# A change to a kernel

A Trainium2 kernel in Tile for eight cores. Each change is traced through the code before it is run; then its result is given, and at the end why.

## The reference

~~~python
import numpy as np
import jax
import jax.numpy as jnp
def _softmax(x, axis=-1):
    return jax.nn.softmax(x, axis=axis)
def _gelu(x):
    return jax.nn.gelu(x, approximate=True)
def _silu(x):
    return jax.nn.silu(x)
def _sigmoid(x):
    return jax.nn.sigmoid(x)
def _layernorm(x, axis=-1, eps=1e-05):
    m = jnp.mean(x, axis=axis, keepdims=True)
    v = jnp.var(x, axis=axis, keepdims=True)
    return (x - m) / jnp.sqrt(v + eps)
def _scatter_add(tgt, idx, src, axis=0):
    return tgt.at[idx].add(src)
def _segment_sum(src, seg, n):
    return jax.ops.segment_sum(src, seg, n)
kernel_name = 'mk_prb_d1_jaxref_r8_2b400a'
def setup_float32(seed: int=0):
    np.random.seed(seed)
    _w = jnp.asarray
    def _L0_attn_setup():
        import jax, jax.numpy as jnp
        import numpy as np
        B, S, D, H, F = (4, 1024, 128, 16, 64)
        DK = D // H
        EPS = 1e-06
        def _heads(x, W, b):
            y = jnp.einsum('bsd,de->bse', x, W) + b
            return y.reshape(x.shape[0], x.shape[1], H, DK).transpose(0, 2, 1, 3)
        key = jax.random.key(0)
        ks = jax.random.split(key, 6)
        scale = 1.0 / np.sqrt(D)
        x = jax.random.normal(ks[0], (B, S, D), dtype=jnp.float32)
        Wq = jax.random.normal(ks[1], (D, D), dtype=jnp.float32) * scale
        Wk = jax.random.normal(ks[2], (D, D), dtype=jnp.float32) * scale
        Wv = jax.random.normal(ks[3], (D, D), dtype=jnp.float32) * scale
        Wo = jax.random.normal(ks[4], (D, D), dtype=jnp.float32) * scale
        rw = jax.random.normal(ks[5], (H, DK, F), dtype=jnp.float32) / np.sqrt(DK)
        zb = jnp.zeros((D,), dtype=jnp.float32)
        return {'x': x, 'Wq': Wq, 'bq': zb, 'Wk': Wk, 'bk': zb, 'Wv': Wv, 'bv': zb, 'Wo': Wo, 'bo': zb, 'rw': rw}
    _L0_attn_in = _L0_attn_setup()
    def _L0_ffn_setup():
        import jax, jax.numpy as jnp
        import numpy as np
        E, H, I = (8, 128, 512)
        B, S = (4, 256)
        key = jax.random.key(0)
        k0, k1, k2, k3 = jax.random.split(key, 4)
        s = 0.02
        return {'hidden_states': jax.random.normal(k0, (B, S, H), dtype=jnp.float32), 'w1': jax.random.normal(k1, (E, H, I), dtype=jnp.float32) * s, 'b1': jnp.zeros((E, I), dtype=jnp.float32), 'w2': jax.random.normal(k2, (E, I, H), dtype=jnp.float32) * s, 'b2': jnp.zeros((E, H), dtype=jnp.float32), 'wr': jax.random.normal(k3, (H, E), dtype=jnp.float32) * s, 'br': jnp.zeros((E,), dtype=jnp.float32)}
    _L0_ffn_in = _L0_ffn_setup()
    _d = {'L0_attn_x': _L0_attn_in['x'], 'L0_attn_Wq': _L0_attn_in['Wq'], 'L0_attn_bq': _L0_attn_in['bq'], 'L0_attn_Wk': _L0_attn_in['Wk'], 'L0_attn_bk': _L0_attn_in['bk'], 'L0_attn_Wv': _L0_attn_in['Wv'], 'L0_attn_bv': _L0_attn_in['bv'], 'L0_attn_Wo': _L0_attn_in['Wo'], 'L0_attn_bo': _L0_attn_in['bo'], 'L0_attn_rw': _L0_attn_in['rw'], 'L0_ffn_w1': _L0_ffn_in['w1'], 'L0_ffn_b1': _L0_ffn_in['b1'], 'L0_ffn_w2': _L0_ffn_in['w2'], 'L0_ffn_b2': _L0_ffn_in['b2'], 'L0_ffn_wr': _L0_ffn_in['wr'], 'L0_ffn_br': _L0_ffn_in['br']}
    _x0 = _d['L0_attn_x']
    _d['L0_attn_x'] = jax.random.normal(jax.random.fold_in(jax.random.key(0), 1), (16, 256, 128), dtype=_x0.dtype)
    del _x0
    return _d
def reference_float32(L0_attn_x, L0_attn_Wq, L0_attn_bq, L0_attn_Wk, L0_attn_bk, L0_attn_Wv, L0_attn_bv, L0_attn_Wo, L0_attn_bo, L0_attn_rw, L0_ffn_w1, L0_ffn_b1, L0_ffn_w2, L0_ffn_b2, L0_ffn_wr, L0_ffn_br):
    def _L0_attn_ref(x, Wq, bq, Wk, bk, Wv, bv, Wo, bo, rw):
        import jax, jax.numpy as jnp
        import numpy as np
        B, S, D, H, F = (4, 1024, 128, 16, 64)
        DK = D // H
        EPS = 1e-06
        def _heads(x, W, b):
            y = jnp.einsum('bsd,de->bse', x, W) + b
            return y.reshape(x.shape[0], x.shape[1], H, DK).transpose(0, 2, 1, 3)
        q = _heads(x, Wq, bq)
        k = _heads(x, Wk, bk)
        v = _heads(x, Wv, bv)
        qp = jax.nn.relu(jnp.einsum('bhsd,hdf->bhsf', q, rw)) + EPS
        kp = jax.nn.relu(jnp.einsum('bhsd,hdf->bhsf', k, rw)) + EPS
        kv = jnp.einsum('bhsf,bhsd->bhfd', kp, v)
        qkv = jnp.einsum('bhsf,bhfd->bhsd', qp, kv)
        norm = jnp.einsum('bhsf,bhf->bhs', qp, kp.sum(axis=2))
        out = qkv / (norm[..., None] + EPS)
        out = out.transpose(0, 2, 1, 3).reshape(x.shape[0], x.shape[1], D)
        return jnp.einsum('bsd,de->bse', out, Wo) + bo
    def _L0_ffn_ref(hidden_states, w1, b1, w2, b2, wr, br):
        import jax, jax.numpy as jnp
        import numpy as np
        E, H, I = (8, 128, 512)
        B, S = (4, 256)
        b, s, h = hidden_states.shape
        x = hidden_states.reshape(-1, h)
        logits = x @ wr + br
        probs = jax.nn.softmax(logits, axis=-1)
        top_p, top_i = jax.lax.top_k(probs, 2)
        gate = top_p[:, 0] / (top_p[:, 0] + top_p[:, 1])
        top1 = top_i[:, 0]
        out = jnp.zeros_like(x)
        n_experts = w1.shape[0]
        for e in range(n_experts):
            hmid = jax.nn.gelu(x @ w1[e] + b1[e], approximate=False)
            hout = hmid @ w2[e] + b2[e]
            mask = top1 == e
            out = out + jnp.where(mask[:, None], hout * gate[:, None], 0.0)
        return out.reshape(b, s, h)
    x = L0_attn_x
    xn = _layernorm(x, axis=-1)
    x = x + _L0_attn_ref(xn, L0_attn_Wq, L0_attn_bq, L0_attn_Wk, L0_attn_bk, L0_attn_Wv, L0_attn_bv, L0_attn_Wo, L0_attn_bo, L0_attn_rw) + _L0_ffn_ref(xn, L0_ffn_w1, L0_ffn_b1, L0_ffn_w2, L0_ffn_b2, L0_ffn_wr, L0_ffn_br)
    return x
_drawn_inputs = setup_float32
def setup_float32(seed=0):
    import zlib
    import numpy as np
    out = dict(_drawn_inputs(seed))
    spreads = {'L0_attn_bq': (0.0, 0.8),
     'L0_attn_bk': (0.0, 0.8),
     'L0_attn_bv': (0.0, 0.1),
     'L0_attn_bo': (0.0, 0.1),
     'L0_ffn_b1': (0.0, 0.636),
     'L0_ffn_b2': (0.0, 0.1),
     'L0_ffn_br': (0.0, 0.1)}
    factors = {}
    for name, (base, spread) in spreads.items():
        noise = np.random.default_rng([zlib.crc32(name.encode()), seed]).standard_normal(out[name].shape)
        drawn = base * np.exp(spread * noise) if base else spread * noise
        out[name] = jnp.asarray(drawn.astype(out[name].dtype))
    for name, factor in factors.items():
        out[name] = (out[name] * factor).astype(out[name].dtype)
    return out
def setup_inputs():
    return {k: jnp.asarray(v).astype(jnp.bfloat16) for k, v in setup_float32(0).items()}
def reference(**inputs):
    out = reference_float32(**{k: v.astype(jnp.float32) for k, v in inputs.items()})
    return jax.tree.map(lambda v: v.astype(jnp.bfloat16), out)
~~~

## The kernel

This version passes the check below.

~~~python
import concourse.bass as bass
import concourse.tile as tile
from concourse import mybir
from concourse.libnrt import ArmIdentity, get_dma_mask_from_physical
F32 = mybir.dt.float32
F16 = mybir.dt.float16
BF = mybir.dt.bfloat16
I32 = mybir.dt.int32
U16 = mybir.dt.uint16
ACTF = mybir.ActivationFunctionType
OP = mybir.AluOpType
AX = mybir.AxisListType
PE, ACT, DVE = mybir.EngineType.PE, mybir.EngineType.Activation, mybir.EngineType.DVE
POOL, SP = mybir.EngineType.Pool, mybir.EngineType.SP
EPS = 1e-6
def input_shard_spec():
    return {"L0_attn_x": (("core_a", "core_b", "hbm"), None, None)}
def kernel(tc, ins, outs):
    nc = tc.nc
    x = ins["L0_attn_x"]
    out = outs[0]
    phys_of = {ArmIdentity(k, n=128).logical: ArmIdentity(k, n=128).pa for k in range(128)}
    with (
        tc.tile_pool(name="w", bufs=1) as wp,
        tc.tile_pool(name="ps", bufs=8, space=bass.MemoryType.PSUM) as pp,
    ):
        def sb(shape, dt, name):
            return wp.tile(shape, dt, name=name)
        def mm(shape=(128, 512), dt=F32, name="mm"):
            return pp.tile(list(shape), dt, name=name, tag="mm")
        order = tc.manual_schedule(engines={PE, ACT, DVE, POOL, SP})
        order.__enter__()
        xs = sb([128, 4, 128], BF, "xs")
        wr = sb([128, 8], BF, "wr")
        rwl = sb([128, 64], BF, "rwl")
        brb = sb([128, 8], BF, "brb")
        bqk = sb([128, 2], BF, "bqk")
        brow = sb([128, 256], BF, "brow")
        b1p = sb([128, 512], BF, "b1p")
        b2p = sb([128, 128], BF, "b2p")
        w1 = sb([128, 8, 512], BF, "w1")
        w2 = sb([128, 8, 512], BF, "w2")
        W = {k: sb([128, 128], BF, k) for k in ("Wk", "Wq", "Wv", "Wo")}
        def ldw(k):
            nc.sync.dma_start(out=W[k][:], in_=ins["L0_attn_" + k][:, :])
        nc.sync.dma_start(out=xs[:].rearrange("p (b j) d -> p b (j d)", b=2), in_=x.rearrange("b (p j) d -> p b (j d)", p=128))
        with nc.allow_non_contiguous_dma(reason="small"):
            nc.scalar.dma_start(out=wr[:], in_=ins["L0_ffn_wr"][:, :])
            nc.scalar.dma_start(out=brb[:], in_=ins["L0_ffn_br"].rearrange("(o d) -> o d", o=1).to_broadcast([128, 8]))
            ldw("Wk")
            nc.sync.dma_start(out=rwl[:], in_=ins["L0_attn_rw"].rearrange("h k f -> (h k) f"))
            nc.sync.dma_start(out=bqk[:, 1:2], in_=ins["L0_attn_bk"].rearrange("(p o) -> p o", o=1))
            ldw("Wq")
            ldw("Wv")
            nc.sync.dma_start(out=bqk[:, 0:1], in_=ins["L0_attn_bq"].rearrange("(p o) -> p o", o=1))
        for g in range(2):
            nc.sync.dma_start(out=w1[:, g * 4:g * 4 + 4, :], in_=ins["L0_ffn_w1"][g * 4:g * 4 + 4].rearrange("e k i -> k e i"))
        ldw("Wo")
        for g in range(2):
            nc.sync.dma_start(out=w2[:, g * 4:g * 4 + 4, :].rearrange("p e (c d) -> p e c d", c=4), in_=ins["L0_ffn_w2"][g * 4:g * 4 + 4].rearrange("e (p c) d -> p e c d", p=128))
        w1v = w1[:].rearrange("k e (p c) -> k e c p", c=4)
        w2v = w2[:].rearrange("p e (c d) -> p e c d", c=4)
        b1v = b1p[:].rearrange("k (p c) -> k c p", c=4)
        ones = sb([128, 512], BF, "ones")
        nc.vector.memset(ones[:], 1.0)
        epst = sb([128, 1], F32, "epst")
        nc.vector.memset(epst[:], 1e-5)
        ltp = sb([128, 4, 128], BF, "ltp")
        nc.vector.memset(ltp[:], 0.0)
        epsm = sb([128, 128], BF, "epsm")
        nc.vector.memset(epsm[:], EPS)
        vaug = sb([128, 4, 16, 9], BF, "vaug")
        nc.vector.memset(vaug[:].rearrange("p c h d -> p (c h) d")[:, :, 8:9], 1.0)
        nc.vector.memset(brow[:], 0.0)
        nc.vector.memset(b1p[:], 0.0)
        nc.vector.memset(b2p[:], 0.0)
        cm = sb([128, 128], BF, "cm")
        nc.gpsimd.memset(cm[:], -1.0 / 128)
        ident = sb([128, 128], BF, "ident")
        nc.gpsimd.memset(ident[:], 1.0)
        nc.gpsimd.affine_select(out=ident[:], in_=ident[:], pattern=[[-1, 128]], compare_op=OP.is_equal, fill=0.0, base=0, channel_multiplier=1)
        nc.gpsimd.affine_select(out=cm[:], in_=cm[:], pattern=[[-1, 128]], compare_op=OP.not_equal, fill=127.0 / 128, base=0, channel_multiplier=1)
        ec = sb([128, 9], F32, "ec")
        nc.gpsimd.iota(ec[:], pattern=[[1, 9]], base=0, channel_multiplier=0, allow_small_or_imprecise_dtypes=True)
        tri = sb([128, 128], BF, "tri")
        nc.gpsimd.memset(tri[:], 1.0)
        nc.gpsimd.affine_select(out=tri[:], in_=tri[:], pattern=[[1, 128]], compare_op=OP.is_gt, fill=0.0, base=0, channel_multiplier=-1)
        hm = sb([128, 16], BF, "hm")
        nc.gpsimd.memset(hm[:], 1.0)
        nc.gpsimd.affine_select(out=hm[:], in_=hm[:], pattern=[[-8, 16]], compare_op=OP.is_ge, fill=0.0, base=0, channel_multiplier=1)
        nc.gpsimd.affine_select(out=hm[:], in_=hm[:], pattern=[[8, 16]], compare_op=OP.is_ge, fill=0.0, base=7, channel_multiplier=-1)
        BD = sb([128, 16, 64], BF, "BD")
        nc.gpsimd.tensor_tensor(out=BD[:], in0=rwl[:].unsqueeze(1).to_broadcast([128, 16, 64]), in1=hm[:].unsqueeze(2).to_broadcast([128, 16, 64]), op=OP.mult)
        bd = BD[:].rearrange("p h f -> p (h f)")
        iot = sb([128, 512], F16, "iot")
        nc.gpsimd.iota(iot[:], pattern=[[1, 512]], base=0, channel_multiplier=0, allow_small_or_imprecise_dtypes=True)
        sel0 = sb([128, 128], BF, "sel0")
        nc.gpsimd.memset(sel0[:], 1.0)
        nc.gpsimd.affine_select(out=sel0[:], in_=sel0[:], pattern=[[0, 128]], compare_op=OP.is_equal, fill=0.0, base=0, channel_multiplier=1)
        nc.gpsimd.dma_start(out=brow[0:1, 0:128], in_=ins["L0_attn_bv"].rearrange("(o d) -> o d", o=1))
        for k in (0, 32):
            nc.gpsimd.dma_start(out=b1p[k:k + 8, :], in_=ins["L0_ffn_b1"][:, :])
        m2 = sb([128, 2], F32, "m2")
        nc.gpsimd.memset(m2[:], 1.0)
        nc.gpsimd.affine_select(out=m2[:, 0:1], in_=m2[:, 0:1], pattern=[[0, 1]], compare_op=OP.is_gt, fill=0.0, base=64, channel_multiplier=-1)
        nc.gpsimd.affine_select(out=m2[:, 1:2], in_=m2[:, 1:2], pattern=[[0, 1]], compare_op=OP.is_ge, fill=0.0, base=-64, channel_multiplier=1)
        nc.gpsimd.dma_start(out=brow[0:1, 128:256], in_=ins["L0_attn_bo"].rearrange("(o d) -> o d", o=1))
        for k in (0, 32):
            nc.gpsimd.dma_start(out=b2p[k:k + 8, :], in_=ins["L0_ffn_b2"][:, :])
        nc.gpsimd.tensor_scalar(out=b1p[32:64, :], in0=b1p[32:64, :], scalar1=-1.0, scalar2=None, op0=OP.mult)
        junk = mm()
        for i in range(24):
            nc.tensor.matmul(junk[:, 0:128], lhsT=ones[:, 0:128], rhs=ones[:, 0:128], start=True, stop=True)
        lp = mm((128, 5, 8))
        nc.tensor.matmul(lp[:, 4, :], lhsT=cm[:], rhs=wr[:], start=True, stop=True)
        wh = sb([128, 8], BF, "wh")
        wl = sb([128, 8], BF, "wl")
        nc.scalar.activation(out=wh[:], in_=lp[:, 4, :], func=ACTF.Copy)
        xTp = mm(dt=BF)
        for c in range(4):
            nc.tensor.transpose(xTp[:, c * 128:(c + 1) * 128], xs[:, c, :], ident[:])
        xT = sb([128, 512], BF, "xT")
        nc.scalar.activation(out=xT[:], in_=xTp[:], func=ACTF.Copy)
        st = sb([128, 4, 6], F32, "st")
        mv = sb([128, 4, 2], F32, "mv")
        for c in range(4):
            nc.vector.bn_stats(out=st[:, c, :], in_=xs[:, c, :])
        nc.vector.tensor_tensor(out=wl[:], in0=lp[:, 4, :], in1=wh[:], op=OP.subtract)
        for c in range(4):
            nc.vector.bn_aggr(out=mv[:, c, :], in_=st[:, c, :])
        rstd = sb([128, 4], F32, "rstd")
        nc.scalar.activation(out=rstd[:], in_=mv[:, :, 1], func=ACTF.Sqrt, bias=epst[:, 0:1])
        dum = sb([128, 1], F32, "dum")
        nc.scalar.activation(out=dum[:], in_=epst[:], func=ACTF.Gelu)
        nc.vector.reciprocal(out=rstd[:], in_=rstd[:])
        lq = mm((128, 4, 8))
        for c in range(4):
            nc.tensor.matmul(lq[:, c, :], lhsT=xT[:, c * 128:(c + 1) * 128], rhs=wh[:], start=True, stop=False)
            nc.tensor.matmul(lq[:, c, :], lhsT=xT[:, c * 128:(c + 1) * 128], rhs=wl[:], start=False, stop=True)
        xn = sb([128, 4, 128], BF, "xn")
        xnTp = mm(dt=BF)
        def norm(c):
            nc.vector.tensor_scalar(out=xn[:, c, :], in0=xs[:, c, :], scalar1=mv[:, c, 0:1], scalar2=rstd[:, c:c + 1], op0=OP.subtract, op1=OP.mult)
            nc.tensor.transpose(xnTp[:, c * 128:(c + 1) * 128], xn[:, c, :], ident[:])
        L = sb([128, 4, 8], F32, "L")
        norm(0)
        nc.vector.tensor_tensor(out=L[:], in0=lq[:], in1=rstd[:].unsqueeze(2).to_broadcast([128, 4, 8]), op=OP.mult)
        norm(1)
        nc.vector.tensor_tensor(out=L[:], in0=L[:], in1=brb[:].unsqueeze(1).to_broadcast([128, 4, 8]), op=OP.add)
        m8 = sb([128, 4, 8], F32, "m8")
        ix = sb([128, 4, 8], U16, "ix")
        norm(2)
        for c in range(4):
            nc.vector.max(out=m8[:, c, :], in_=L[:, c, :])
        norm(3)
        for c in range(4):
            nc.vector.max_index(out=ix[:, c, :], in_max=m8[:, c, :], in_values=L[:, c, :])
        M = sb([128, 4, 8], BF, "M")
        nc.vector.tensor_tensor(out=ltp[:, :, 0:8], in0=ix[:, :, 0:1].to_broadcast([128, 4, 8]), in1=ec[:, 0:8].unsqueeze(1).to_broadcast([128, 4, 8]), op=OP.is_lt)
        nc.vector.tensor_tensor(out=M[:], in0=ix[:, :, 0:1].to_broadcast([128, 4, 8]), in1=ec[:, 0:8].unsqueeze(1).to_broadcast([128, 4, 8]), op=OP.is_equal)
        nc.vector.tensor_tensor(out=ltp[:, :, 32:40], in0=ix[:, :, 0:1].to_broadcast([128, 4, 8]), in1=ec[:, 1:9].unsqueeze(1).to_broadcast([128, 4, 8]), op=OP.is_lt)
        xnT = sb([128, 512], BF, "xnT")
        nc.scalar.activation(out=xnT[:], in_=xnTp[:], func=ACTF.Copy)
        qT = sb([128, 512], BF, "qT")
        kT = sb([128, 512], BF, "kT")
        kp = sb([128, 4, 1024], BF, "kp")
        qp = sb([128, 8, 512], BF, "qp")
        kvb = sb([128, 2, 8, 2, 9], BF, "kvb")
        att = sb([128, 4, 16, 8], BF, "att")
        va = vaug[:].rearrange("p c h d -> p c (h d)")
        def proj(t, wn, i):
            p = mm()
            nc.tensor.matmul(p[:], lhsT=W[wn][:], rhs=xnT[:], start=True, stop=True)
            nc.scalar.activation(out=t[:], in_=p[:], func=ACTF.Identity, bias=bqk[:, i:i + 1])
        def vproj():
            p = mm()
            for c in range(4):
                nc.tensor.matmul(p[:, c * 128:(c + 1) * 128], lhsT=sel0[:], rhs=brow[:, 0:128], start=True, stop=False)
                nc.tensor.matmul(p[:, c * 128:(c + 1) * 128], lhsT=xnT[:, c * 128:(c + 1) * 128], rhs=W["Wv"][:], start=False, stop=True)
            nc.scalar.activation(out=vaug[:].rearrange("p c h d -> p (c h) d")[:, :, 0:8], in_=p[:].rearrange("p (g d) -> p g d", d=8), func=ACTF.Copy)
        def relu(o, i, act):
            if act:
                nc.scalar.activation(out=o, in_=i, func=ACTF.Relu)
            else:
                nc.vector.tensor_scalar_max(out=o, in0=i, scalar1=0.0)
        def kfeat(c, hf, act):
            p = mm()
            nc.tensor.matmul(p[:], lhsT=kT[:, c * 128:(c + 1) * 128], rhs=bd[:, hf * 512:(hf + 1) * 512], start=True, stop=True)
            relu(kp[:, c, hf * 512:(hf + 1) * 512], p[:], act)
        def qfeat(j, act):
            p = mm()
            nc.tensor.matmul(p[:], lhsT=bd[:, j * 128:(j + 1) * 128], rhs=qT[:], start=True, stop=True)
            relu(qp[:, j, :], p[:], act)
        def kvmat(b):
            kvp = mm((128, 144))
            for c in (2 * b, 2 * b + 1):
                nc.tensor.matmul(kvp[:], lhsT=epsm[:], rhs=va[:, c, :], start=(c == 2 * b), stop=False, skip_group_check=True)
            for c in (2 * b, 2 * b + 1):
                for j in range(8):
                    nc.tensor.matmul(kvp[:, j * 18:(j + 1) * 18], lhsT=kp[:, c, j * 128:(j + 1) * 128], rhs=va[:, c, j * 18:(j + 1) * 18], start=False, stop=(j == 7 and c == 2 * b + 1), skip_group_check=True)
            nc.vector.tensor_tensor(out=kvb[:, b], in0=kvp[:].rearrange("p (j t d) -> p j t d", t=2, d=9), in1=m2[:].unsqueeze(1).unsqueeze(3).to_broadcast([128, 8, 2, 9]), op=OP.mult)
        def qkv(b):
            kb = kvb[:, b].rearrange("p j t d -> p (j t d)")
            op_ = mm((128, 2, 144))
            for cc in range(2):
                c = 2 * b + cc
                nc.tensor.matmul(op_[:, cc, :], lhsT=epsm[:], rhs=kb, start=True, stop=False, skip_group_check=True)
                for j in range(8):
                    nc.tensor.matmul(op_[:, cc, j * 18:(j + 1) * 18], lhsT=qp[:, j, c * 128:(c + 1) * 128], rhs=kb[:, j * 18:(j + 1) * 18], start=False, stop=(j == 7), skip_group_check=True)
            o4 = op_[:].rearrange("p c (h d) -> p c h d", d=9)
            rn = sb([128, 2, 16], F32, f"rn{b}")
            nc.vector.tensor_scalar_add(out=rn[:], in0=o4[:, :, :, 8], scalar1=EPS)
            nc.vector.reciprocal(out=rn[:], in_=rn[:])
            nc.vector.tensor_tensor(out=att[:, 2 * b:2 * b + 2], in0=o4[:, :, :, 0:8], in1=rn[:].unsqueeze(3).to_broadcast([128, 2, 16, 8]), op=OP.mult)
        q = mm((128, 64))
        qv = q[:, 0:32].rearrange("p (c e) -> p c e", e=8)
        for c in range(4):
            nc.tensor.matmul(qv, lhsT=ones[:, 0:128], rhs=ltp[:, c, 0:8].unsqueeze(1).to_broadcast([128, 4, 8]), start=(c == 0), stop=False, skip_group_check=True)
        for c in range(3):
            nc.tensor.matmul(qv[:, c + 1:4, :], lhsT=ones[:, 0:128], rhs=M[:, c, :].unsqueeze(1).to_broadcast([128, 3 - c, 8]), start=False, stop=False, skip_group_check=True)
        nc.tensor.matmul(qv, lhsT=tri[:], rhs=M[:], start=False, stop=False, skip_group_check=True)
        for c in range(4):
            nc.tensor.matmul(q[:, 40:41], lhsT=ltp[:, c, :], rhs=ones[:, 0:1], start=False, stop=(c == 3), skip_group_check=True)
        proj(kT, "Wk", 1)
        proj(qT, "Wq", 0)
        mq = sb([128, 4, 8], F32, "mq")
        nc.vector.tensor_tensor(out=mq[:], in0=qv, in1=M[:], op=OP.mult)
        row = sb([1, 2, 9], F32, "row")
        nc.vector.memset(row[:, 0, 8:9], 512.0)
        nc.vector.memset(row[:, 1, 8:9], 0.0)
        nc.vector.tensor_copy(out=row[0:1, 0, 0:8], in_=q[0:1, 0:8])
        pos = sb([128, 4], F32, "pos")
        nc.vector.tensor_reduce(out=pos[:], in_=mq[:], axis=AX.X, op=OP.add)
        nc.vector.tensor_scalar(out=row[0:1, 1, 0:8], in0=q[0:1, 0:8], scalar1=-1.0, scalar2=512.0, op0=OP.mult, op1=OP.add)
        thr = sb([128, 1], F32, "thr")
        nc.vector.tensor_copy(out=thr[:], in_=q[:, 40:41])
        P = sb([128, 4, 512], BF, "P")
        for c in range(4):
            nc.vector.tensor_scalar(out=P[:, c, :], in0=iot[:], scalar1=pos[:, c:c + 1], scalar2=None, op0=OP.is_equal)
        nums = sb([1, 10], I32, "nums")
        z = sb([1, 2, 9], F32, "z")
        n2 = sb([1, 2], F32, "n2")
        nc.vector.tensor_scalar(out=z[:], in0=row[:], scalar1=0.0, scalar2=None, op0=OP.is_equal)
        nc.vector.tensor_scalar_max(out=nums[0:1, 0:3], in0=row[0:1, 0, 2:5], scalar1=1.0)
        nc.vector.tensor_scalar_max(out=nums[0:1, 3:6], in0=row[0:1, 1, 4:7], scalar1=1.0)
        nc.vector.tensor_reduce(out=n2[:], in_=z[:], axis=AX.X, op=OP.add)
        nc.vector.scalar_tensor_tensor(out=z[:], in0=z[:], scalar=1000.0, in1=row[:], op0=OP.mult, op1=OP.add)
        nc.vector.tensor_scalar(out=nums[0:1, 8:9], in0=n2[0:1, 0:1], scalar1=-1.0, scalar2=None, op0=OP.add)
        nc.vector.tensor_scalar(out=nums[0:1, 9:10], in0=n2[0:1, 1:2], scalar1=-1.0, scalar2=8.0, op0=OP.mult, op1=OP.add)
        nc.vector.tensor_reduce(out=nums[0:1, 6:8], in_=z[:], axis=AX.X, op=OP.min)
        oh = sb([128, 512], BF, "oh")
        nc.vector.tensor_scalar(out=oh[:], in0=iot[:], scalar1=thr[:, 0:1], scalar2=None, op0=OP.is_ge)
        vproj()
        kfeat(0, 0, True)
        kfeat(0, 1, True)
        kfeat(1, 0, True)
        kfeat(1, 1, True)
        xsp = mm()
        for c in range(4):
            nc.tensor.matmul(xsp[:], lhsT=xn[:, c, :], rhs=P[:, c, :], start=(c == 0), stop=(c == 3))
        xsT = sb([128, 512], BF, "xsT")
        nc.vector.tensor_copy(out=xsT[:, 0:256], in_=xsp[:, 0:256])
        nc.scalar.activation(out=xsT[:, 256:512], in_=xsp[:, 256:512], func=ACTF.Copy)
        why = "clamped to the window by the max and min above"
        _, fe = nc.values_load_multi_w_load_instructions(nums[0:1, 8:10], engines=[POOL], min_val=0, max_val=7, skip_runtime_bounds_check_because=why)
        wf1 = sb([128, 2, 512], BF, "wf1")
        wf2 = sb([128, 2, 512], BF, "wf2")
        for s in range(2):
            nc.gpsimd.tensor_copy(out=wf1[:, s, :], in_=w1[:, bass.ds(fe[s], 1), :].squeeze(1))
        for s in range(2):
            nc.gpsimd.tensor_copy(out=wf2[:, s, :], in_=w2[:, bass.ds(fe[s], 1), :].squeeze(1))
        nc.gpsimd.tensor_scalar(out=b2p[32:64, :], in0=b2p[32:64, :], scalar1=-1.0, scalar2=None, op0=OP.mult)
        wf1v = wf1[:].rearrange("k e (p c) -> k e c p", c=4)
        wf2v = wf2[:].rearrange("p e (c d) -> p e c d", c=4)
        g = sb([128, 4], F32, "g")
        nc.vector.tensor_tensor(out=g[:], in0=m8[:, :, 0], in1=m8[:, :, 1], op=OP.subtract)
        nc.scalar.activation(out=g[:], in_=g[:], func=ACTF.Tanh, scale=0.5)
        nc.vector.tensor_scalar(out=g[:], in0=g[:], scalar1=0.5, scalar2=0.5, op0=OP.mult, op1=OP.add)
        kfeat(2, 0, True)
        kfeat(2, 1, False)
        kfeat(3, 0, True)
        kfeat(3, 1, False)
        _, nv = nc.values_load_multi_w_load_instructions(nums[0:1, 0:8], engines=[PE], min_val=1, max_val=512, skip_runtime_bounds_check_because=why)
        regs = [nc.tensor.shape_register(i) for i in range(8)]
        passes = [(3, 2, 0), (2, 1, 0), (1, 0, 0), (4, 3, 1), (5, 4, 1), (6, 5, 1), ("f", 6, 0), ("f", 7, 1)]
        sides = [0, 0, 0, 1, 1, 1, 0, 1]
        for k in (0, 4):
            nc.tensor.move_shape(regs[k:k + 4], [[(-1 if sides[i] else 1, nv[i])] for i in range(k, k + 4)])
        def win(a, i, side):
            return (a[:, ::-1] if side else a).shape_from_register(regs[i])
        PT = sb([128, 4, 512], BF, "PT")
        def ptrans(s, act):
            tp = mm(dt=BF)
            for c in range(4):
                nc.tensor.transpose(tp[:, c * 128:(c + 1) * 128], P[:, c, s * 128:(s + 1) * 128], ident[:])
            if act:
                nc.scalar.activation(out=PT[:, s, :], in_=tp[:], func=ACTF.Copy)
            else:
                nc.vector.tensor_copy(out=PT[:, s, :], in_=tp[:])
        h = sb([128, 4, 512], BF, "h")
        def up(c):
            p = mm()
            for (e, i, side) in passes:
                lw = wf1v[:, side, c, :] if e == "f" else w1v[:, e, c, :]
                nc.tensor.matmul(win(p[:], i, side), lhsT=lw, rhs=win(xsT[:], i, side), start=True, stop=False, skip_group_check=True)
                nc.tensor.matmul(win(p[:], i, side), lhsT=b1v[:, c, :], rhs=win(oh[:], i, side), start=False, stop=True, skip_group_check=True)
            nc.scalar.activation(out=h[:, c, :], in_=p[:], func=ACTF.Gelu)
        ptrans(0, False)
        ptrans(1, True)
        kvmat(0)
        kvmat(1)
        qfeat(0, False)
        qfeat(1, True)
        up(0)
        qfeat(2, False)
        qfeat(3, True)
        up(1)
        qfeat(4, False)
        qfeat(5, False)
        up(2)
        qfeat(6, False)
        qfeat(7, False)
        up(3)
        ptrans(2, False)
        ptrans(3, True)
        qkv(0)
        qkv(1)
        yp = mm()
        for (e, i, side) in passes:
            for c in range(4):
                lw = wf2v[:, side, c, :] if e == "f" else w2v[:, e, c, :]
                nc.tensor.matmul(win(yp[:], i, side), lhsT=lw, rhs=win(h[:, c, :], i, side), start=(c == 0), stop=(c == 3), skip_group_check=True)
        attT = sb([128, 512], BF, "attT")
        atp = mm(dt=BF)
        for c in range(4):
            nc.tensor.transpose(atp[:, c * 128:(c + 1) * 128], att[:, c].rearrange("p h d -> p (h d)"), ident[:])
        nc.scalar.activation(out=attT[:], in_=atp[:], func=ACTF.Copy)
        yT = sb([128, 512], BF, "yT")
        nc.vector.tensor_copy(out=yT[:, 0:256], in_=yp[:, 0:256])
        nc.scalar.activation(out=yT[:, 256:512], in_=yp[:, 256:512], func=ACTF.Copy)
        acc = mm()
        nc.tensor.matmul(acc[:], lhsT=ident[:], rhs=xs[:].rearrange("p c d -> p (c d)"), start=True, stop=False, skip_group_check=True)
        for c in range(4):
            nc.tensor.matmul(acc[:, c * 128:(c + 1) * 128], lhsT=sel0[:], rhs=brow[:, 128:256], start=False, stop=False, skip_group_check=True)
            nc.tensor.matmul(acc[:, c * 128:(c + 1) * 128], lhsT=attT[:, c * 128:(c + 1) * 128], rhs=W["Wo"][:], start=False, stop=(c == 3), skip_group_check=True)
        ys = sb([128, 4, 128], BF, "ys")
        ysp = [mm((128, 256)) for _ in range(2)]
        for s in range(4):
            o = ysp[s // 2][:, (s % 2) * 128:(s % 2) * 128 + 128]
            nc.tensor.matmul(o, lhsT=oh[:, s * 128:(s + 1) * 128], rhs=b2p[:], start=True, stop=False, skip_group_check=True)
            nc.tensor.matmul(o, lhsT=yT[:, s * 128:(s + 1) * 128], rhs=ident[:], start=False, stop=True, skip_group_check=True)
        nc.vector.tensor_copy(out=ys[:, 0:2, :].rearrange("p c d -> p (c d)"), in_=ysp[0][:])
        nc.scalar.activation(out=ys[:, 2:4, :].rearrange("p c d -> p (c d)"), in_=ysp[1][:], func=ACTF.Copy)
        res = sb([128, 4, 128], F32, "res")
        nc.scalar.activation(out=res[:].rearrange("p c d -> p (c d)"), in_=acc[:], func=ACTF.Copy)
        fin = sb([128, 4, 128], BF, "fin")
        ob = [mm((128, 256)) for _ in range(2)]
        for c in range(4):
            o = ob[c // 2][:, (c % 2) * 128:(c % 2) * 128 + 128]
            for s in range(4):
                nc.tensor.matmul(o, lhsT=PT[:, s, c * 128:(c + 1) * 128], rhs=ys[:, s, :], start=(s == 0), stop=(s == 3))
            if c % 2:
                for d in (c - 1, c):
                    nc.vector.scalar_tensor_tensor(out=fin[:, d, :], in0=ob[c // 2][:, (d % 2) * 128:(d % 2) * 128 + 128], scalar=g[:, d:d + 1], in1=res[:, d, :], op0=OP.mult, op1=OP.add)
        order.__exit__(None, None, None)
        gath = sb([128, 8, 512], BF, "gath")
        f2 = fin[:].rearrange("p c d -> p (c d)")
        ov = out.rearrange("(r b) (p j) d -> p r b (j d)", b=2, p=128)
        gv = gath[:].rearrange("p r (b e) -> p r b e", b=2)
        with tc.collective(replica_groups=[list(range(8))], shared_outs=[gath[:]], sems=1) as cc:
            for arm in tc.SwitchCoreId([POOL, SP], n=128):
                r = arm.logical % 8
                dst = phys_of[arm.logical - r]
                if r:
                    mask = get_dma_mask_from_physical(arm.pa.phys, dst.phys)
                    cc.remote_dma(gath[:, r, :], f2, remote_sem=cc.sems[0], pid=dst.pnc, routing_id=dst.rid, dma_engine_mask=mask)
                else:
                    inc = sum(bin(get_dma_mask_from_physical(phys_of[arm.logical + k].phys, arm.pa.phys)).count("1") for k in range(1, 8))
                    nc.sync.dma_start(out=ov[:, 0], in_=fin[:].rearrange("p (b j) d -> p b (j d)", b=2))
                    cc.wait_entry_barrier(synchronizes=[gath[:]])
                    cc.wait_inc(cc.sems[0], inc, acquire=[gath[:]])
                    for k in range(1, 8):
                        nc.sync.dma_start(out=ov[:, k], in_=gv[:, k])
~~~

## The check

Each version is built for the chip and then run in the instruction-level simulator with its race detector on. The run must end, and the outputs must be finite and agree with the reference within bounds. A version can fail by a data race, a semaphore race, a deadlock, NaN or inf, wrong values, a read of memory that it has not written, or a refusal by the build. The simulator fills memory that was never written with NaN and refuses most reads of bytes that still belong to an earlier tile. Tile gives a tile its slot at its first write; tiles of one tag take their slots in the order in which the code first writes them, while other ready work may be reordered; a deadlock over slots is found when the kernel is built. The race detector takes semaphore waits and drains, with what follows from them, as order. Queue order serves between TensorE's matmuls and transposes, except in the row-tile case below; on another engine it does not order a compute instruction's write after an earlier compute instruction's read, whatever the distance. It also counts as data races, when nothing orders them, two engines on one PSUM bank and 32-partition quadrant, reads included; two matmuls from different row tiles of one tiling mode into one bank and quadrant; and two Pool instructions in which different Q7 cores both read or both write the same 16 partitions, the cores being counted from each operand's start partition. A wait on an engine's compute instruction covers its earlier compute instructions. Most reads of SBUF or PSUM bytes last written under another tensor's name are refused, padding included.

## Change 1, to the kernel above

~~~diff
--- before.py
+++ after.py
@@ -35,45 +35,53 @@
         rwl = sb([128, 64], BF, "rwl")
         brb = sb([128, 8], BF, "brb")
         bqk = sb([128, 2], BF, "bqk")
-        brow = sb([128, 256], BF, "brow")
+        bvb = sb([128, 128], BF, "bvb")
+        bob = sb([128, 128], BF, "bob")
         b1p = sb([128, 512], BF, "b1p")
         b2p = sb([128, 128], BF, "b2p")
+        ones = sb([128, 128], BF, "ones")
+        nc.vector.memset(ones[:], 1.0)
+        nc.vector.memset(b1p[:], 0.0)
+        nc.vector.memset(b2p[:], 0.0)
         w1 = sb([128, 8, 512], BF, "w1")
         w2 = sb([128, 8, 512], BF, "w2")
         W = {k: sb([128, 128], BF, k) for k in ("Wk", "Wq", "Wv", "Wo")}
         def ldw(k):
             nc.sync.dma_start(out=W[k][:], in_=ins["L0_attn_" + k][:, :])
         nc.sync.dma_start(out=xs[:].rearrange("p (b j) d -> p b (j d)", b=2), in_=x.rearrange("b (p j) d -> p b (j d)", p=128))
-        with nc.allow_non_contiguous_dma(reason="small"):
+        def bcast(k, n):
+            return ins[k].rearrange("(o d) -> o d", o=1).to_broadcast([128, n])
+        with nc.allow_non_contiguous_dma(reason="bias columns"):
             nc.scalar.dma_start(out=wr[:], in_=ins["L0_ffn_wr"][:, :])
-            nc.scalar.dma_start(out=brb[:], in_=ins["L0_ffn_br"].rearrange("(o d) -> o d", o=1).to_broadcast([128, 8]))
             ldw("Wk")
+            nc.scalar.dma_start(out=brb[:], in_=bcast("L0_ffn_br", 8))
             nc.sync.dma_start(out=rwl[:], in_=ins["L0_attn_rw"].rearrange("h k f -> (h k) f"))
-            nc.sync.dma_start(out=bqk[:, 1:2], in_=ins["L0_attn_bk"].rearrange("(p o) -> p o", o=1))
+            nc.scalar.dma_start(out=bqk[:, 1:2], in_=ins["L0_attn_bk"].rearrange("(p o) -> p o", o=1))
             ldw("Wq")
+            nc.scalar.dma_start(out=bqk[:, 0:1], in_=ins["L0_attn_bq"].rearrange("(p o) -> p o", o=1))
             ldw("Wv")
-            nc.sync.dma_start(out=bqk[:, 0:1], in_=ins["L0_attn_bq"].rearrange("(p o) -> p o", o=1))
+        nc.sync.dma_start(out=b1p[0:8, :], in_=ins["L0_ffn_b1"][:, :])
         for g in range(2):
             nc.sync.dma_start(out=w1[:, g * 4:g * 4 + 4, :], in_=ins["L0_ffn_w1"][g * 4:g * 4 + 4].rearrange("e k i -> k e i"))
+        nc.sync.dma_start(out=bvb[:], in_=bcast("L0_attn_bv", 128))
+        nc.sync.dma_start(out=bob[:], in_=bcast("L0_attn_bo", 128))
         ldw("Wo")
+        nc.sync.dma_start(out=b2p[0:8, :], in_=ins["L0_ffn_b2"][:, :])
         for g in range(2):
             nc.sync.dma_start(out=w2[:, g * 4:g * 4 + 4, :].rearrange("p e (c d) -> p e c d", c=4), in_=ins["L0_ffn_w2"][g * 4:g * 4 + 4].rearrange("e (p c) d -> p e c d", p=128))
         w1v = w1[:].rearrange("k e (p c) -> k e c p", c=4)
         w2v = w2[:].rearrange("p e (c d) -> p e c d", c=4)
         b1v = b1p[:].rearrange("k (p c) -> k c p", c=4)
-        ones = sb([128, 512], BF, "ones")
-        nc.vector.memset(ones[:], 1.0)
         epst = sb([128, 1], F32, "epst")
         nc.vector.memset(epst[:], 1e-5)
+        dum = sb([128, 2], F32, "dum")
+        nc.scalar.activation(out=dum[:, 0:1], in_=epst[:], func=ACTF.Sqrt)
         ltp = sb([128, 4, 128], BF, "ltp")
         nc.vector.memset(ltp[:], 0.0)
         epsm = sb([128, 128], BF, "epsm")
         nc.vector.memset(epsm[:], EPS)
         vaug = sb([128, 4, 16, 9], BF, "vaug")
         nc.vector.memset(vaug[:].rearrange("p c h d -> p (c h) d")[:, :, 8:9], 1.0)
-        nc.vector.memset(brow[:], 0.0)
-        nc.vector.memset(b1p[:], 0.0)
-        nc.vector.memset(b2p[:], 0.0)
         cm = sb([128, 128], BF, "cm")
         nc.gpsimd.memset(cm[:], -1.0 / 128)
         ident = sb([128, 128], BF, "ident")
@@ -89,28 +97,26 @@
         nc.gpsimd.memset(hm[:], 1.0)
         nc.gpsimd.affine_select(out=hm[:], in_=hm[:], pattern=[[-8, 16]], compare_op=OP.is_ge, fill=0.0, base=0, channel_multiplier=1)
         nc.gpsimd.affine_select(out=hm[:], in_=hm[:], pattern=[[8, 16]], compare_op=OP.is_ge, fill=0.0, base=7, channel_multiplier=-1)
-        BD = sb([128, 16, 64], BF, "BD")
-        nc.gpsimd.tensor_tensor(out=BD[:], in0=rwl[:].unsqueeze(1).to_broadcast([128, 16, 64]), in1=hm[:].unsqueeze(2).to_broadcast([128, 16, 64]), op=OP.mult)
+        h4 = sb([128, 4], BF, "h4")
+        nc.gpsimd.tensor_tensor(out=h4[:], in0=hm[:, 0:4], in1=hm[:, 4:8], op=OP.add)
+        nc.gpsimd.tensor_tensor(out=h4[:], in0=h4[:], in1=hm[:, 8:12], op=OP.add)
+        nc.gpsimd.tensor_tensor(out=h4[:], in0=h4[:], in1=hm[:, 12:16], op=OP.add)
+        BD = sb([128, 4, 64], BF, "BD")
+        nc.gpsimd.tensor_tensor(out=BD[:], in0=rwl[:].unsqueeze(1).to_broadcast([128, 4, 64]), in1=h4[:].unsqueeze(2).to_broadcast([128, 4, 64]), op=OP.mult)
         bd = BD[:].rearrange("p h f -> p (h f)")
         iot = sb([128, 512], F16, "iot")
         nc.gpsimd.iota(iot[:], pattern=[[1, 512]], base=0, channel_multiplier=0, allow_small_or_imprecise_dtypes=True)
-        sel0 = sb([128, 128], BF, "sel0")
-        nc.gpsimd.memset(sel0[:], 1.0)
-        nc.gpsimd.affine_select(out=sel0[:], in_=sel0[:], pattern=[[0, 128]], compare_op=OP.is_equal, fill=0.0, base=0, channel_multiplier=1)
-        nc.gpsimd.dma_start(out=brow[0:1, 0:128], in_=ins["L0_attn_bv"].rearrange("(o d) -> o d", o=1))
-        for k in (0, 32):
-            nc.gpsimd.dma_start(out=b1p[k:k + 8, :], in_=ins["L0_ffn_b1"][:, :])
         m2 = sb([128, 2], F32, "m2")
         nc.gpsimd.memset(m2[:], 1.0)
         nc.gpsimd.affine_select(out=m2[:, 0:1], in_=m2[:, 0:1], pattern=[[0, 1]], compare_op=OP.is_gt, fill=0.0, base=64, channel_multiplier=-1)
         nc.gpsimd.affine_select(out=m2[:, 1:2], in_=m2[:, 1:2], pattern=[[0, 1]], compare_op=OP.is_ge, fill=0.0, base=-64, channel_multiplier=1)
-        nc.gpsimd.dma_start(out=brow[0:1, 128:256], in_=ins["L0_attn_bo"].rearrange("(o d) -> o d", o=1))
-        for k in (0, 32):
-            nc.gpsimd.dma_start(out=b2p[k:k + 8, :], in_=ins["L0_ffn_b2"][:, :])
-        nc.gpsimd.tensor_scalar(out=b1p[32:64, :], in0=b1p[32:64, :], scalar1=-1.0, scalar2=None, op0=OP.mult)
+        xb = sb([128, 4, 128], F32, "xb")
+        nc.gpsimd.tensor_tensor(out=xb[:], in0=xs[:], in1=bob[:].unsqueeze(1).to_broadcast([128, 4, 128]), op=OP.add)
         junk = mm()
-        for i in range(24):
-            nc.tensor.matmul(junk[:, 0:128], lhsT=ones[:, 0:128], rhs=ones[:, 0:128], start=True, stop=True)
+        def warm(n):
+            for _ in range(n):
+                nc.tensor.matmul(junk[:, 0:128], lhsT=ones[:], rhs=ones[:], start=True, stop=True)
+        warm(17)
         lp = mm((128, 5, 8))
         nc.tensor.matmul(lp[:, 4, :], lhsT=cm[:], rhs=wr[:], start=True, stop=True)
         wh = sb([128, 8], BF, "wh")
@@ -119,6 +125,7 @@
         xTp = mm(dt=BF)
         for c in range(4):
             nc.tensor.transpose(xTp[:, c * 128:(c + 1) * 128], xs[:, c, :], ident[:])
+        warm(5)
         xT = sb([128, 512], BF, "xT")
         nc.scalar.activation(out=xT[:], in_=xTp[:], func=ACTF.Copy)
         st = sb([128, 4, 6], F32, "st")
@@ -130,13 +137,13 @@
             nc.vector.bn_aggr(out=mv[:, c, :], in_=st[:, c, :])
         rstd = sb([128, 4], F32, "rstd")
         nc.scalar.activation(out=rstd[:], in_=mv[:, :, 1], func=ACTF.Sqrt, bias=epst[:, 0:1])
-        dum = sb([128, 1], F32, "dum")
-        nc.scalar.activation(out=dum[:], in_=epst[:], func=ACTF.Gelu)
+        nc.scalar.activation(out=dum[:, 1:2], in_=epst[:], func=ACTF.Gelu)
         nc.vector.reciprocal(out=rstd[:], in_=rstd[:])
         lq = mm((128, 4, 8))
         for c in range(4):
             nc.tensor.matmul(lq[:, c, :], lhsT=xT[:, c * 128:(c + 1) * 128], rhs=wh[:], start=True, stop=False)
             nc.tensor.matmul(lq[:, c, :], lhsT=xT[:, c * 128:(c + 1) * 128], rhs=wl[:], start=False, stop=True)
+        warm(8)
         xn = sb([128, 4, 128], BF, "xn")
         xnTp = mm(dt=BF)
         def norm(c):
@@ -175,22 +182,22 @@
         def vproj():
             p = mm()
             for c in range(4):
-                nc.tensor.matmul(p[:, c * 128:(c + 1) * 128], lhsT=sel0[:], rhs=brow[:, 0:128], start=True, stop=False)
-                nc.tensor.matmul(p[:, c * 128:(c + 1) * 128], lhsT=xnT[:, c * 128:(c + 1) * 128], rhs=W["Wv"][:], start=False, stop=True)
-            nc.scalar.activation(out=vaug[:].rearrange("p c h d -> p (c h) d")[:, :, 0:8], in_=p[:].rearrange("p (g d) -> p g d", d=8), func=ACTF.Copy)
-        def relu(o, i, act):
-            if act:
-                nc.scalar.activation(out=o, in_=i, func=ACTF.Relu)
-            else:
-                nc.vector.tensor_scalar_max(out=o, in0=i, scalar1=0.0)
-        def kfeat(c, hf, act):
-            p = mm()
-            nc.tensor.matmul(p[:], lhsT=kT[:, c * 128:(c + 1) * 128], rhs=bd[:, hf * 512:(hf + 1) * 512], start=True, stop=True)
-            relu(kp[:, c, hf * 512:(hf + 1) * 512], p[:], act)
-        def qfeat(j, act):
-            p = mm()
-            nc.tensor.matmul(p[:], lhsT=bd[:, j * 128:(j + 1) * 128], rhs=qT[:], start=True, stop=True)
-            relu(qp[:, j, :], p[:], act)
+                nc.tensor.matmul(p[:, c * 128:(c + 1) * 128], lhsT=xnT[:, c * 128:(c + 1) * 128], rhs=W["Wv"][:], start=True, stop=True)
+            nc.vector.tensor_tensor(out=vaug[:, :, :, 0:8], in0=p[:].rearrange("p (c h d) -> p c h d", c=4, d=8), in1=bvb[:].rearrange("p (h d) -> p h d", d=8).unsqueeze(1).to_broadcast([128, 4, 16, 8]), op=OP.add)
+        def kfeat(b):
+            ps = [mm((128, 2, 256)) for _ in range(4)]
+            for c in range(2):
+                for r in range(4):
+                    t = (2 * b + c) * 128
+                    nc.tensor.matmul(ps[r][:, c, :], lhsT=kT[32 * r:32 * r + 32, t:t + 128], rhs=bd[32 * r:32 * r + 32, :], start=True, stop=True, skip_group_check=True)
+            for r in range(4):
+                nc.scalar.activation(out=kp[:, 2 * b:2 * b + 2, r * 256:(r + 1) * 256], in_=ps[r][:], func=ACTF.Relu)
+        def qfeat(k):
+            ps = [mm() for _ in range(4)]
+            for r in range(4):
+                nc.tensor.matmul(ps[r][:], lhsT=bd[32 * r:32 * r + 32, k * 128:(k + 1) * 128], rhs=qT[32 * r:32 * r + 32, :], start=True, stop=True)
+            for r in range(4):
+                nc.vector.tensor_scalar(out=qp[:, 2 * r + k, :], in0=ps[r][:], scalar1=0.0, scalar2=EPS, op0=OP.max, op1=OP.add)
         def kvmat(b):
             kvp = mm((128, 144))
             for c in (2 * b, 2 * b + 1):
@@ -204,9 +211,8 @@
             op_ = mm((128, 2, 144))
             for cc in range(2):
                 c = 2 * b + cc
-                nc.tensor.matmul(op_[:, cc, :], lhsT=epsm[:], rhs=kb, start=True, stop=False, skip_group_check=True)
                 for j in range(8):
-                    nc.tensor.matmul(op_[:, cc, j * 18:(j + 1) * 18], lhsT=qp[:, j, c * 128:(c + 1) * 128], rhs=kb[:, j * 18:(j + 1) * 18], start=False, stop=(j == 7), skip_group_check=True)
+                    nc.tensor.matmul(op_[:, cc, j * 18:(j + 1) * 18], lhsT=qp[:, j, c * 128:(c + 1) * 128], rhs=kb[:, j * 18:(j + 1) * 18], start=True, stop=True, skip_group_check=True)
             o4 = op_[:].rearrange("p c (h d) -> p c h d", d=9)
             rn = sb([128, 2, 16], F32, f"rn{b}")
             nc.vector.tensor_scalar_add(out=rn[:], in0=o4[:, :, :, 8], scalar1=EPS)
@@ -223,6 +229,7 @@
             nc.tensor.matmul(q[:, 40:41], lhsT=ltp[:, c, :], rhs=ones[:, 0:1], start=False, stop=(c == 3), skip_group_check=True)
         proj(kT, "Wk", 1)
         proj(qT, "Wq", 0)
+        kfeat(0)
         mq = sb([128, 4, 8], F32, "mq")
         nc.vector.tensor_tensor(out=mq[:], in0=qv, in1=M[:], op=OP.mult)
         row = sb([1, 2, 9], F32, "row")
@@ -250,11 +257,7 @@
         nc.vector.tensor_reduce(out=nums[0:1, 6:8], in_=z[:], axis=AX.X, op=OP.min)
         oh = sb([128, 512], BF, "oh")
         nc.vector.tensor_scalar(out=oh[:], in0=iot[:], scalar1=thr[:, 0:1], scalar2=None, op0=OP.is_ge)
-        vproj()
-        kfeat(0, 0, True)
-        kfeat(0, 1, True)
-        kfeat(1, 0, True)
-        kfeat(1, 1, True)
+        nc.vector.tensor_scalar(out=b1p[32:40, :], in0=b1p[0:8, :], scalar1=-1.0, scalar2=None, op0=OP.mult)
         xsp = mm()
         for c in range(4):
             nc.tensor.matmul(xsp[:], lhsT=xn[:, c, :], rhs=P[:, c, :], start=(c == 0), stop=(c == 3))
@@ -269,17 +272,14 @@
             nc.gpsimd.tensor_copy(out=wf1[:, s, :], in_=w1[:, bass.ds(fe[s], 1), :].squeeze(1))
         for s in range(2):
             nc.gpsimd.tensor_copy(out=wf2[:, s, :], in_=w2[:, bass.ds(fe[s], 1), :].squeeze(1))
-        nc.gpsimd.tensor_scalar(out=b2p[32:64, :], in0=b2p[32:64, :], scalar1=-1.0, scalar2=None, op0=OP.mult)
         wf1v = wf1[:].rearrange("k e (p c) -> k e c p", c=4)
         wf2v = wf2[:].rearrange("p e (c d) -> p e c d", c=4)
         g = sb([128, 4], F32, "g")
         nc.vector.tensor_tensor(out=g[:], in0=m8[:, :, 0], in1=m8[:, :, 1], op=OP.subtract)
         nc.scalar.activation(out=g[:], in_=g[:], func=ACTF.Tanh, scale=0.5)
         nc.vector.tensor_scalar(out=g[:], in0=g[:], scalar1=0.5, scalar2=0.5, op0=OP.mult, op1=OP.add)
-        kfeat(2, 0, True)
-        kfeat(2, 1, False)
-        kfeat(3, 0, True)
-        kfeat(3, 1, False)
+        kfeat(1)
+        vproj()
         _, nv = nc.values_load_multi_w_load_instructions(nums[0:1, 0:8], engines=[PE], min_val=1, max_val=512, skip_runtime_bounds_check_because=why)
         regs = [nc.tensor.shape_register(i) for i in range(8)]
         passes = [(3, 2, 0), (2, 1, 0), (1, 0, 0), (4, 3, 1), (5, 4, 1), (6, 5, 1), ("f", 6, 0), ("f", 7, 1)]
@@ -305,22 +305,17 @@
                 nc.tensor.matmul(win(p[:], i, side), lhsT=lw, rhs=win(xsT[:], i, side), start=True, stop=False, skip_group_check=True)
                 nc.tensor.matmul(win(p[:], i, side), lhsT=b1v[:, c, :], rhs=win(oh[:], i, side), start=False, stop=True, skip_group_check=True)
             nc.scalar.activation(out=h[:, c, :], in_=p[:], func=ACTF.Gelu)
+        up(0)
         ptrans(0, False)
+        qfeat(0)
+        up(1)
         ptrans(1, True)
+        qfeat(1)
+        up(2)
         kvmat(0)
         kvmat(1)
-        qfeat(0, False)
-        qfeat(1, True)
-        up(0)
-        qfeat(2, False)
-        qfeat(3, True)
-        up(1)
-        qfeat(4, False)
-        qfeat(5, False)
-        up(2)
-        qfeat(6, False)
-        qfeat(7, False)
         up(3)
+        nc.vector.tensor_scalar(out=b2p[32:40, :], in0=b2p[0:8, :], scalar1=-1.0, scalar2=None, op0=OP.mult)
         ptrans(2, False)
         ptrans(3, True)
         qkv(0)
@@ -339,10 +334,8 @@
         nc.vector.tensor_copy(out=yT[:, 0:256], in_=yp[:, 0:256])
         nc.scalar.activation(out=yT[:, 256:512], in_=yp[:, 256:512], func=ACTF.Copy)
         acc = mm()
-        nc.tensor.matmul(acc[:], lhsT=ident[:], rhs=xs[:].rearrange("p c d -> p (c d)"), start=True, stop=False, skip_group_check=True)
-        for c in range(4):
-            nc.tensor.matmul(acc[:, c * 128:(c + 1) * 128], lhsT=sel0[:], rhs=brow[:, 128:256], start=False, stop=False, skip_group_check=True)
-            nc.tensor.matmul(acc[:, c * 128:(c + 1) * 128], lhsT=attT[:, c * 128:(c + 1) * 128], rhs=W["Wo"][:], start=False, stop=(c == 3), skip_group_check=True)
+        for c in range(4):
+            nc.tensor.matmul(acc[:, c * 128:(c + 1) * 128], lhsT=attT[:, c * 128:(c + 1) * 128], rhs=W["Wo"][:], start=True, stop=True)
         ys = sb([128, 4, 128], BF, "ys")
         ysp = [mm((128, 256)) for _ in range(2)]
         for s in range(4):
@@ -352,7 +345,7 @@
         nc.vector.tensor_copy(out=ys[:, 0:2, :].rearrange("p c d -> p (c d)"), in_=ysp[0][:])
         nc.scalar.activation(out=ys[:, 2:4, :].rearrange("p c d -> p (c d)"), in_=ysp[1][:], func=ACTF.Copy)
         res = sb([128, 4, 128], F32, "res")
-        nc.scalar.activation(out=res[:].rearrange("p c d -> p (c d)"), in_=acc[:], func=ACTF.Copy)
+        nc.vector.tensor_tensor(out=res[:].rearrange("p c d -> p (c d)"), in0=acc[:], in1=xb[:].rearrange("p c d -> p (c d)"), op=OP.add)
         fin = sb([128, 4, 128], BF, "fin")
         ob = [mm((128, 256)) for _ in range(2)]
         for c in range(4):
@@ -367,17 +360,19 @@
         f2 = fin[:].rearrange("p c d -> p (c d)")
         ov = out.rearrange("(r b) (p j) d -> p r b (j d)", b=2, p=128)
         gv = gath[:].rearrange("p r (b e) -> p r b e", b=2)
-        with tc.collective(replica_groups=[list(range(8))], shared_outs=[gath[:]], sems=1) as cc:
+        with tc.collective(replica_groups=[list(range(8))], shared_outs=[gath[:]], sems=2) as cc:
             for arm in tc.SwitchCoreId([POOL, SP], n=128):
                 r = arm.logical % 8
                 dst = phys_of[arm.logical - r]
+                def lanes(k):
+                    return get_dma_mask_from_physical(phys_of[arm.logical - r + k].phys, dst.phys)
                 if r:
-                    mask = get_dma_mask_from_physical(arm.pa.phys, dst.phys)
-                    cc.remote_dma(gath[:, r, :], f2, remote_sem=cc.sems[0], pid=dst.pnc, routing_id=dst.rid, dma_engine_mask=mask)
+                    cc.remote_dma(gath[:, r, :], f2, remote_sem=cc.sems[r // 4], pid=dst.pnc, routing_id=dst.rid, dma_engine_mask=lanes(r))
                 else:
-                    inc = sum(bin(get_dma_mask_from_physical(phys_of[arm.logical + k].phys, arm.pa.phys)).count("1") for k in range(1, 8))
                     nc.sync.dma_start(out=ov[:, 0], in_=fin[:].rearrange("p (b j) d -> p b (j d)", b=2))
                     cc.wait_entry_barrier(synchronizes=[gath[:]])
-                    cc.wait_inc(cc.sems[0], inc, acquire=[gath[:]])
-                    for k in range(1, 8):
-                        nc.sync.dma_start(out=ov[:, k], in_=gv[:, k])
+                    for half in range(2):
+                        ks = range(max(1, 4 * half), 4 * half + 4)
+                        cc.wait_inc(cc.sems[half], sum(bin(lanes(k)).count("1") for k in ks), acquire=[gath[:, ks[0]:ks[-1] + 1, :]])
+                        for k in ks:
+                            nc.sync.dma_start(out=ov[:, k], in_=gv[:, k])
~~~

### Trace

**Step 1. The diff in order.**
- Tiles: `brow` gives way to `bvb` and `bob`. `ones` shrinks to [128, 128] and is set earlier, along with the `b1p` and `b2p` memsets.
- DMA: `brb` and the `bqk` columns go on the ACT queue. `b1p[0:8]`, `bvb`, `bob` and `b2p[0:8]` go on SP. The Pool DMAs vanish.
- `dum` becomes [128, 2] with an early Sqrt.
- `h4` is new and `BD` shrinks to [128, 4, 64]. `sel0` is gone. `xb` (F32, Pool) is new.
- `warm(17)`, `warm(5)`, `warm(8)` write `junk`.
- `vproj` adds its bias on DVE. `kfeat` and `qfeat` use 32-row slices and four `mm` tiles each.
- `qkv` drops the `epsm` matmul, and `qp` carries EPS instead.
- `b1p[32:40]` and `b2p[32:40]` are negated on DVE.
- The calls around `up` are reordered. `acc` loses its residual and bias matmuls, and `res` adds `xb`.
- The gather uses two semaphores.

**Step 2. Removed names and the smaller `ones`.** Both users of `sel0` and `brow` (`vproj` and `acc`) are rewritten. The remaining uses of `ones` are `ones[:]` in `warm`, `ones[:, 0:128]` and `ones[:, 0:1]`, all inside 128 columns. `relu` had no callers besides the two rewritten functions. No stale name is left.

**Step 3. Bias rows.** Does a memset land after the DMA? `nc.vector.memset(b1p[:], 0.0)` precedes `nc.sync.dma_start(out=b1p[0:8, :]...)` in the code, and the overlap makes the DMA wait on DVE. DVE waits on nothing from SP there. Next, `b1p[32:40, :]` is written from `b1p[0:8, :]`: one SBUF input, eight partitions, starts 0 and 32. The Trainium skill's hang clause needs two SBUF tensor inputs, so it does not apply.

Rows 0..7 multiply `n >= start_e`, and rows 32..39 hold minus the bias against `n >= end_e`. Other rows are memset zeros while `oh` is finite. The sum telescopes to the token's own expert bias. `up` and the `ysp` matmuls come later in the code than these writes. Bias content is right.

**Step 4. Broadcast loads.** `bcast("L0_attn_bv", 128)` has a step 0 partition and a contiguous 256-byte run, repeated on the source only. It sits outside `allow_non_contiguous_dma`, but its last dimension is dense; the two-byte columns of `bqk` stay inside. Of compute instructions, the loads on the SP queue wait only for DVE memsets, so Pool waiting for `bob` in `xb` closes no cycle.

**Step 5. `BD` values.** `hm[p, h]` is 1 when p//8 == h. Adding the four groups of columns gives `h4[p, j]` = 1 when (p//8)%4 == j. For p = 100, the head is 12, so j = 0. In `kfeat`, r = 3 reads partitions 96..127, heads 12..15, giving 256 columns to `kp[..., 768:1024]`; head 12 begins at 12·64 = 768. For r = 0 it is 0..255, and for r = 1 heads 4..7 at 256. In `qfeat`, columns k·128 hold heads 4r+2k and 4r+2k+1, and block `2 * r + k` holds heads 4r+2k onward. With r = 2, k = 1: block 5, heads 10 and 11. The layouts agree with `kvmat` and `qkv`.

The Pool adds start every operand at partition 0, so each Q7 core touches only its own partitions.

**Step 6. Row tiles and banks.** Could two row tiles meet in one bank? `ps[r]` is one `mm` tile per r: [128, 2, 256] F32 is 2048 bytes, exactly one bank. c = 0 and c = 1 of one r share a row tile and use disjoint columns. The second `start=True` clears bits, not data, and nothing accumulates. K = 32 slices start at 0, 32, 64, 96, which the Trainium skill gives as row-tile positions.

Slot reuse is the sharper question, as `junk` has no reader and is written with all 128 rows. A `kfeat(0)` tile may take its bank. But `kfeat(0)` reads `kT`, which ACT writes after the `proj` matmul, which stands behind `warm(8)` on TensorE. The wait on ACT therefore covers every `junk` write. All other reused banks were last read by ACT or DVE, and the release waits for those readers.

**Step 7. Slots.** First writes go `junk`, `lp`, `xTp`, `lq`, `xnTp`, `q`, two `proj` tiles: eight. `kfeat(0)` then needs four: `junk` ended with `warm(8)`, while `lp`, `xTp` and `lq` are read by ACT or DVE work that stands before. `xsp` and `kfeat(1)` follow `xnTp`, `q`, the `proj` tiles and later ones; DVE's `mq`, `row` and `thr` reads of `q` need only earlier PE work. `qfeat` writes four tiles before its first evacuation, within eight. `up(0)`, `ptrans(0)`, `qfeat(0)`, `up(1)` occupy 1+1+4+1 at most. At the end `yp`, `atp`, `acc`, two `ysp` and two `ob` make seven, with `op_` read earlier by DVE. No evacuation stands on its engine behind work that needs the slot it frees, so no cycle forms.

**Step 8. Attention arithmetic.** `vproj`: `p` viewed as [128, 4, 16, 8] plus `bvb` broadcast, written to `vaug[:, :, :, 0:8]`. That is three free dimensions, one PSUM input. Column 8 remains the memset 1.0.

Does dropping `epsm` in `qkv` lose EPS? `op0=OP.max, op1=OP.add` puts EPS in `qp` itself, and summing (q + EPS)·kb equals the former pair of terms. Each 18-column matmul has `start=True, stop=True`, so bit clearing by a neighbour harms nothing. `kvmat` keeps its `epsm` term for `kp`, whose Relu adds none. The sums agree.

**Step 9. Residual.** `xb` = x + bo in F32; `res` = `acc` + `xb` with one PSUM operand. `acc` holds four single matmuls in disjoint columns. Pool reads only SBUF for `xb`. The `xs` layout is token by feature in each chunk, matching `acc`. Right.

**Step 10. The gather.** Senders r = 1..3 use `sems[0]` and r = 4..7 use `sems[1]`. The root waits for the popcount of `lanes(1..3)` and then `lanes(4..7)`. Sender and root both evaluate `get_dma_mask_from_physical(phys_of[base + k].phys, dst.phys)` with the same k, so totals match. Could a partial count satisfy the wait? Each total is the full sum of its group, so every engine's increment is needed; splitting the semaphores keeps the groups apart.

The first acquire is `gath[:, 1:4, :]` and reads k = 1, 2, 3; the second is `gath[:, 4:8, :]` and reads 4..7. Row 0 is never read. The entry barrier still covers all of `gath`. How `wait_inc` treats the unacquired row 0 is not printed; no line reads it.

**Step 11. Small remainders.** `dum` columns are written once each and never read; the Sqrt reads `epst` after its memset. `xb` adds 2 KiB per partition, while `BD` and `ones` shrink.

**Step 12. Weighing.** No fault was found. The riskiest new access is the 32-row writes of `kfeat(0)` into a bank that may have been `junk`'s. The `kT` dependency through `nc.scalar.activation(out=t[:], in_=p[:], func=ACTF.Identity, ...)` closes it. Residual doubt is in the builder's handling of row slices at partition 96 and in the split acquire. The forecast is a pass.

Verdict before the run: it passes the check (chance of passing: 86 in 100).

### Result

The version passed the check.

## Why change 1 passed

A near version gave wrong values:

~~~text
AssertionError: relative error 1.027789e-01 > 2e-2
assert 0.10277887700993522 < 0.02
~~~

From that version to this one:

~~~diff
--- before.py
+++ after.py
@@ -40,4 +40,8 @@
         b1p = sb([128, 512], BF, "b1p")
         b2p = sb([128, 128], BF, "b2p")
+        ones = sb([128, 128], BF, "ones")
+        nc.vector.memset(ones[:], 1.0)
+        nc.vector.memset(b1p[:], 0.0)
+        nc.vector.memset(b2p[:], 0.0)
         w1 = sb([128, 8, 512], BF, "w1")
         w2 = sb([128, 8, 512], BF, "w2")
@@ -69,6 +73,4 @@
         w2v = w2[:].rearrange("p e (c d) -> p e c d", c=4)
         b1v = b1p[:].rearrange("k (p c) -> k c p", c=4)
-        ones = sb([128, 128], BF, "ones")
-        nc.vector.memset(ones[:], 1.0)
         epst = sb([128, 1], F32, "epst")
         nc.vector.memset(epst[:], 1e-5)
@@ -81,6 +83,4 @@
         vaug = sb([128, 4, 16, 9], BF, "vaug")
         nc.vector.memset(vaug[:].rearrange("p c h d -> p (c h) d")[:, :, 8:9], 1.0)
-        nc.vector.memset(b1p[:], 0.0)
-        nc.vector.memset(b2p[:], 0.0)
         cm = sb([128, 128], BF, "cm")
         nc.gpsimd.memset(cm[:], -1.0 / 128)
~~~

The place most easily broken is the zero fill of the bias tiles. `nc.sync.dma_start(out=b1p[0:8, :]...)` and its `b2p` twin moved from the Pool queue, where they stood below the memsets, to SP near the top. Tile derives write-after-write order from the order in which the code makes the accesses. With `nc.vector.memset(b1p[:], 0.0)` and `nc.vector.memset(b2p[:], 0.0)` printed before the loads, each load waits for its memset and rows 0..7 keep the biases.

The near version has those two memsets after `vaug`, below the loads. The memsets then follow the loads, rows 0..7 become zero, and the later `b1p[32:40, :]` and `b2p[32:40, :]` negate zeros. Both expert biases drop out: finite values, every access ordered, hence "relative error 1.027789e-01 > 2e-2" and no race. `L0_ffn_b1` has spread 0.636, so the loss is large. The move of `ones` in the same diff changes no value.

The other risk, row tiles sharing a bank, is closed by giving each `r` its own one-bank tile in `ps`, and `junk` lies behind the `kT` dependency.

The trace in hindsight. The forecast was right. Step 3 decided it: it asked whether a memset lands after the DMA and closed that with the code order of memset and load, exactly what the near version reverses. Step 5's head indices recount correctly (head 12 at 768; block 5 holds heads 10 and 11). Step 7's closing count holds too: `yp`, `atp`, `acc`, two `ysp` and two `ob` are seven, and the two `op_` tiles that it leaves out, from `qkv(0)` and `qkv(1)`, are read by DVE earlier in the code, so eight slots serve. The result settles the doubts over row slices at partition 96 and the split acquire for the build and the simulator only; on a chip, not run.

To carry over. When a load into part of a tile moves in the code, check that the fill of the whole tile is still written before it: Tile keeps whichever order the code gives, so a reversed pair is race-free but wipes the data.
